# A change to a kernel

A Trainium2 kernel in raw Bass. Each change is traced through the code before it is run; then its result is given, and at the end why.

## The inputs

From the reference program:

~~~python
kernel_name = 'mk_macaron_d2_jaxref_r8_84f7f8'
~~~

The reference program's inputs, by name, type and shape:

~~~text
L0_attn_x: float32 [2, 1024, 128]
L0_attn_Wq: float32 [128, 128]
L0_attn_Wk: float32 [128, 128]
L0_attn_Wv: float32 [128, 128]
L0_attn_Wo: float32 [128, 128]
L0_attn_Wg: float32 [16, 128]
L0_attn_bg: float32 [16]
L0_ffn_Wr: float32 [128, 8]
L0_ffn_br: float32 [8]
L0_ffn_W1: float32 [8, 128, 128]
L0_ffn_b1: float32 [8, 128]
L0_ffn_W2: float32 [8, 128, 128]
L0_ffn_b2: float32 [8, 128]
L1_attn_Wq: float32 [128, 128]
L1_attn_bq: float32 [128]
L1_attn_Wk: float32 [128, 128]
L1_attn_bk: float32 [128]
L1_attn_Wv: float32 [128, 128]
L1_attn_bv: float32 [128]
L1_attn_gamma: float32 [128]
L1_attn_beta: float32 [128]
L1_ffn_Wr: float32 [128, 8]
L1_ffn_W1: float32 [8, 128, 512]
L1_ffn_b1: float32 [8, 512]
L1_ffn_W2: float32 [8, 512, 128]
L1_ffn_b2: float32 [8, 128]
~~~

## The kernel

This version passes the check below. Parts that the changes do not touch are left out, as marked.

~~~python
from contextlib import ExitStack
import concourse.bass as bass
from concourse import mybir
ALU = mybir.AluOpType
ACT = mybir.ActivationFunctionType
AX = mybir.AxisListType
F32 = mybir.dt.float32
BF16 = mybir.dt.bfloat16
U32 = mybir.dt.uint32
I32 = mybir.dt.int32
P = 128
B, S = 2, 1024
N = B * S
T = N // P
TB = S // P
E = 8
CAP = N // E
F1 = 512
FB = F1 // P
NT = T + E - 1
H, DH = 16, 8
EPS = 1e-5
QSCALE = DH ** -0.5
BIG = 65536.0
WB = F1 + FB * P + FB
NG = H // 4
GR = B * NG
PAIRS = 9
KQ = PAIRS * DH
MR = 96
Q3R = 3
HQ = TB // 2
NPT = 8
MI = 2
LEAD = 3
NBB = 3
STEPS = [(0, j) for j in range(TB)] + [(1, j) for j in range(TB) ]
NS = len(STEPS)
COLS = {}
def _columns():
    at = 0
    for name, width in (
        ("ident", P), ("tri", P), ("r8", P), ("r16", P), ("e256", P), ("jt", P), ("ti", NT * E),
        ("f0_wr", E), ("f0_br", E), ("f0_b1", E), ("f1_wr", E), ("a0_bg", 1), ("a1_bq", 1), ("a1_bk", 1),
        ("f0_w1", E * P), ("f0_w2", E * P), ("f0_b2", E * P),
        ("a0_wq", P), ("a0_wk", P), ("a0_wg", P), ("a0_wv", DH * P), ("a0_wo", DH * P),
        ("a1_wq", P), ("a1_wk", P), ("a1_wv", P), ("a1_bv", P), ("a1_gamma", P), ("a1_beta", P),
    ):
        COLS[name] = (at, width)
        at += width
    return at
NCOL = _columns()
EARLY = COLS["f0_w1"][0]
FFN0 = COLS["a0_wq"][0]
def head_of(group, g):
    u, ab = (group % NG) // 2, group % 2
    return 8 * u + 2 * g + ab
def attention_turns():
    turns = []
    for hh in range(4 * GR):
        for i in range(TB):
            turns.append(("A", hh, i))
            if i == MI and hh >= 1:
                turns.append(("M", hh - 1, 0))
    turns.append(("M", 4 * GR - 1, 0))
    return turns
def attention_plan():
    turns = attention_turns()
    plan, at = [], 0
# ... lines 70 to 76 left out
        G, s = divmod(m, NS)
# ... lines 78 to 92 left out
def macaron_kernel(nc, x_in, params, f1_pack, f1_b2, out):
    with ExitStack() as ctx:
        def sb(name, shape, dt=F32):
            return ctx.enter_context(nc.sbuf_tensor(name, shape, dt))
        def sem(name):
            return ctx.enter_context(nc.semaphore(name))
        X = sb("X", [P, T, P])
        XN = sb("XN", [P, T, P])
        XNT = sb("XNT", [P, N])
        C = sb("C", [P, NCOL])
        TRI = sb("TRI", [P, P], BF16)
        ONES = sb("ONES", [P, P], BF16)
        IDB = sb("IDB", [P, P], BF16)
        STATS = sb("STATS", [P, T, 6])
        MV = sb("MV", [P, T, 2])
        RSTD = sb("RSTD", [P, T])
        ZERO = sb("ZERO", [P, P])
        LG = sb("LG", [P, T, E])
        LMAX = sb("LMAX", [P, T])
        EX = sb("EX", [P, T, E])
        SUM = sb("SUM", [P, T])
        GATE = sb("GATE", [P, T])
        HIT = sb("HIT", [P, T * E])
        NTH = sb("NTH", [P, T * E])
        MASK = sb("MASK", [P, E, T])
        MASKB = sb("MASKB", [P, E * T], BF16)
        INCL = sb("INCL", [P, E * T])
        POS = sb("POS", [P, E * T])
        PRD = sb("PRD", [P, E, T])
        SLOT = sb("SLOT", [P, T])
        PLACE = sb("PLACE", [P, T])
        KEPT = sb("KEPT", [P, T])
        SCAT = sb("SCAT", [P, T])
        GATH = sb("GATH", [P, T])
        EFF = sb("EFF", [P, T])
        CMP = sb("CMP", [P, E, T])
        TILES = sb("TILES", [P, E])
        ENDS = sb("ENDS", [P, E])
        BASE = sb("BASE", [P, E])
        CMP2 = sb("CMP2", [P, NT, E])
        OWNER = sb("OWNER", [P, NT])
        OWNERI = sb("OWNERI", [P, NT], I32)
        SCATI = sb("SCATI", [P, T], U32)
        GATHI = sb("GATHI", [P, T], U32)
        ARENA = sb("ARENA", [P, 32768])
        class Carve:
            def __init__(self):
                self.at = 0
            def __call__(self, *shape):
                size = 1
                for s in shape:
                    size *= s
                a = ARENA[:, self.at:self.at + size]
                self.at += size
                assert self.at <= 32768
                return a
            def bf(self, size):
                a = ARENA[:, self.at:self.at + size // 2].bitcast(BF16)
                self.at += size // 2
                assert self.at <= 32768
                return a
        WEIGHTS = 32768 - E * (WB + P)
        WT = ARENA[:, WEIGHTS:WEIGHTS + E * WB]
        B2 = ARENA[:, WEIGHTS + E * WB:32768]
        m = Carve()
        XG = m(T * P).rearrange("p (t d) -> p t d", t=T)
        YG = m(T * P).rearrange("p (t d) -> p t d", t=T)
        XS = m(NT * P).rearrange("p (t d) -> p t d", t=NT)
        XST = m(NT * P)
        EO = m(NT * P).rearrange("p (t d) -> p t d", t=NT)
        HB = m(2 * F1).rearrange("p (r f) -> p r f", r=2)
        HG = m(2 * F1).rearrange("p (r f) -> p r f", r=2)
# ... lines 165 to 167 left out
        KT = m(N)
        QT = m(N)
        GT = m(N)
        RL = m(2 * 512).rearrange("p (r n) -> p r n", r=2)
        MN = m(2 * 512).rearrange("p (r n) -> p r n", r=2)
        EXQ = m(2 * 512).rearrange("p (r n) -> p r n", r=2)
        KV = m(2 * S).rearrange("p (r n) -> p r n", r=2)
        ST = m(2 * S).rearrange("p (r n) -> p r n", r=2)
        QS = m(2 * S).rearrange("p (r n) -> p r n", r=2)
        m = Carve()
        Q3 = m.bf(Q3R * 4 * S).rearrange("p (r g n) -> p r g n", r=Q3R, g=4)
        K3 = m.bf(Q3R * 4 * S).rearrange("p (r g n) -> p r g n", r=Q3R, g=4)
        SPLIT = m.at
        PT = m(NPT * 512).rearrange("p (r n) -> p r n", r=NPT)
        MD = m(NPT * P).rearrange("p (r n) -> p r n", r=NPT)
        ZT = m(2 * S).rearrange("p (r n) -> p r n", r=2)
        assert m.at >= SPLIT + 2 * N + 3 * N // 2
        V9 = m(T * H * 9).rearrange("p (t h j) -> p t h j", t=T, h=H)
        ONE8 = m(32)
        NM = m(4 * TB).rearrange("p (r i) -> p r i", r=4)
        NMR = m(4 * TB).rearrange("p (r i) -> p r i", r=4)
        M3 = m.bf(4 * 3 * TB).rearrange("p (r c) -> p r c", r=4)
        MT = m.bf(4 * P).rearrange("p (r c) -> p r c", r=4)
        RD = m(32).rearrange("p (c g) -> p c g", g=4)
        assert m.at <= WEIGHTS
        sp0 = ARENA[:, SPLIT:SPLIT + 2 * N + 3 * N // 2]
        QF = sp0[:, 0:N]
        RF = sp0[:, N:2 * N]
        PART = sp0[:, 2 * N:2 * N + 3 * N // 2].bitcast(BF16).rearrange("p (a n) -> p a n", a=3)
        Z = XNT[:, :].rearrange("p (t d) -> p t d", t=T)
        PS = ctx.enter_context(nc.psum_tensor("PS", [P, 8, 512], F32))
        sx = nc.dram_tensor("slots_x", [NT * P, P], F32, kind="Internal").ap()
        sy = nc.dram_tensor("slots_y", [NT * P, P], F32, kind="Internal").ap()
        qd = nc.dram_tensor("q_parts", [3, P, N], BF16, kind="Internal").ap()
        kd = nc.dram_tensor("k_parts", [3, P, N], BF16, kind="Internal").ap()
        def col(name, k=None, n=None):
            at, width = COLS[name]
            if k is None:
                return C[:, at:at + width]
            return C[:, at + k:at + k + n]
        x_loaded = [sem(f"x_loaded{c}") for c in range(4)]
        early_loaded = sem("early_loaded")
        ffn0_loaded = sem("ffn0_loaded")
        rest_loaded = sem("rest_loaded")
# ... lines 212 to 214 left out
        dve_step = sem("dve_step")
        pool_step = sem("pool_step")
        act_step = sem("act_step")
        var_ready = sem("var_ready")
        std_ready = sem("std_ready")
        xn_ready = sem("xn_ready")
# ... lines 221 to 242 left out
        gathered = [sem(f"gathered{k}") for k in range(T)]
        x_updated = sem("x_updated")
        g_done = sem("g_done")
        g_ready = sem("g_ready")
# ... lines 247 to 250 left out
        qk_ready = sem("qk_ready")
        v_done = sem("v_done")
        kv_done = sem("kv_done")
        state_done = sem("state_done")
        qs_done = sem("qs_done")
        lin_used = sem("lin_used")
        lin_done = sem("lin_done")
        proj_done = sem("proj_done")
        qf_done = sem("qf_done")
        rest1_done = sem("rest1_done")
        part1_done = sem("part1_done")
        parts_done = sem("parts_done")
        parts_stored = sem("parts_stored")
        vproj_done = sem("vproj_done")
        v9_ones = sem("v9_ones")
        v9_ready = sem("v9_ready")
        ring_zeroed = sem("ring_zeroed")
        ring_loaded = [sem(f"ring_loaded{k}") for k in range(Q3R)]
        a_scores = sem("a_scores")
        a_max = sem("a_max")
        m_split = sem("m_split")
        m_turned = sem("m_turned")
        m_copied = sem("m_copied")
        m_rows = [sem(f"m_rows{k}") for k in range(4)]
        b_scores = sem("b_scores")
        b_exp = sem("b_exp")
# ... lines 277 to 286 left out
        STAGES = (("ffn0", 0, 0), ("lin", 1, None), ("ffn0", 2, 1), ("ffn1", 3, 2), ("soft", 4, None), ("ffn1", 5, 3))
        def tiles_of(kind):
            return T if kind == "ffn0" else NT
        def chunks_of(kind):
            n = tiles_of(kind)
            return [(a, min(a + 4, n)) for a in range(0, n, 4)]
        def before(k, per0, per1):
            return min(k, 2) * per0 + max(k - 2, 0) * per1
# ... lines 295 to 297 left out
        def columns(m):
            half, j = STEPS[m % NS]
            if half == 0:
                return 4 * P, (P * j if j < HQ else None)
            return 4 * P, (P * (j - HQ) if j >= HQ else None)
        def masked_before(m):
            return 4 * (2 * HQ * (m // NS) + sum(columns(k)[1] is not None for k in range(m % NS)))
        def head_number(hh):
            G, g = divmod(hh, 4)
            return G // NG, head_of(G, g)
        block = ctx.enter_context(nc.Block())
        @block.sync
        def _(sp):
            for a in range(0, T, 4):
                sp.dma_start(X[:, a:a + 4, :], x_rows[:, a:a + 4, :]).then_inc(x_loaded[a // 4], 16)
            sp.dma_start(C[:, 0:EARLY], params[:, 0:EARLY]).then_inc(early_loaded, 16)
            sp.dma_start(C[:, EARLY:FFN0], params[:, EARLY:FFN0]).then_inc(ffn0_loaded, 16)
            sp.dma_start(C[:, FFN0:NCOL], params[:, FFN0:NCOL]).then_inc(rest_loaded, 16)
            sp.wait_ge(zero_made, 1)
            for t in range(NT):
                sp.dma_start(sx_rows[:, t, :], ZERO[:, :]).then_inc(zeroed, 16)
            for e in range(E):
                sp.dma_start(WT[:, e * WB:(e + 1) * WB], f1_pack[e]).then_inc(w_loaded, 16)
            sp.dma_start(B2[:, :], f1_b2[:, :]).then_inc(w_loaded, 16)
            def moe(kind, k):
                sp.wait_ge(scattered, 16 * T * (k + 1))
                for c, (a, b) in enumerate(chunks_of(kind)):
                    sp.dma_start(XS[:, a:b, :], sx_rows[:, a:b, :]).then_inc(xs_loaded[c], 16)
                for i in range(E if kind == "ffn0" else NT):
                    store(kind, k, i)
            def store(kind, k, i):
                sp.wait_ge(eo_copied, before(k, E, NT) + i + 1)
                a, b = (2 * i, 2 * i + 2) if kind == "ffn0" else (i, i + 1)
                sp.dma_start(sy_rows[:, a:b, :], EO[:, a:b, :]).then_inc(eo_stored, 16)
            def soft():
                for w, dst in enumerate((qd, kd)):
                    sp.wait_ge(parts_done, w + 1)
                    for a in range(3):
                        sp.dma_start(dst[a], PART[:, a, :]).then_inc(parts_stored, 16)
                sp.wait_ge(parts_stored, 96)
                sp.wait_ge(ring_zeroed, 3)
                def load_group(G):
                    b, ring = G // NG, G % Q3R
                    u, ab = (G % NG) // 2, G % 2
                    for a in range(3):
                        for c in range(3):
                            row = (3 * a + c) * DH
                            for dst, src, part in ((Q3, qd, a), (K3, kd, c)):
                                v = src[part].rearrange("(u g s d) n -> u s d g n", u=2, g=4, s=2)
                                sp.dma_start(dst[row:row + DH, ring, :, :], v[u, ab, :, :, b * S:(b + 1) * S]
                                             ).then_inc(ring_loaded[ring], 16)
                for G in range(Q3R):
                    load_group(G)
                for x in plan:
                    if x[0] == "M":
                        hh = x[1]
                        G, g = divmod(hh, 4)
                        sp.wait_ge(m_copied, hh + 1)
                        for r in range(3):
                            sp.dma_start(Q3[MR + r:MR + r + 1, G % Q3R, g, :].rearrange("o (i n) -> o i n", i=TB),
                                         MT[r * TB:(r + 1) * TB, hh % 4, :]).then_inc(m_rows[hh % 4], 16)
                    if x[0] == "V" and x[1] % NS == NS - 1:
                        G = x[1] // NS
                        if G + Q3R < GR:
                            sp.wait_ge(pv_done, NS * (G + 1))
                            load_group(G + Q3R)
            for kind, ln, k in STAGES:
                if kind in ("ffn0", "ffn1"):
# ... lines 366 to 368 left out
            for t in range(T):
                sp.wait_ge(x_updated, T * 3 + t + 1)
                sp.dma_start(out_rows[:, t, :], X[:, t, :]).then_inc(out_stored, 16)
            sp.wait_ge(out_stored, 16 * T)
        @block.tensor
        def _(pe):
            ident = col("ident")
            def norm_turned(ln, kind):
                wr = col("f0_wr" if kind == "ffn0" else "f1_wr")
                def logits(c):
                    pe.wait_ge(xt_copied, 4 * ln + c + 1)
                    for t in range(4 * c, 4 * c + 4):
                        i = nc.tensor.matmul(PS[:, 2, t * E:(t + 1) * E], XNT[:, t * P:(t + 1) * P], wr,
                                             start=True, stop=True)
                    return i
                for c in range(T // 4):
                    pe.wait_ge(xn_ready, T * ln + 4 * c + 4)
                    if 4 * ln + c >= 2:
                        pe.wait_ge(xt_copied, 4 * ln + c - 1)
# ... lines 388 to 401 left out
                def turn(c):
                    a, b = chunks[c]
                    pe.wait_ge(xs_loaded[c], 16 * (k + 1 if c < 4 else k - 1))
                    if c >= 2:
                        pe.wait_ge(xs_copied, nb + c - 1)
                    for t in range(a, b):
                        i = nc.tensor.transpose(PS[:, c % 2, (t - a) * P:(t - a + 1) * P], XS[:, t, :], ident)
                    i.then_inc(xs_turned, 1)
# ... lines 410 to 412 left out
                    def up(e):
                        pe.wait_ge(xs_copied, nb + e // 2 + 1)
                        if e >= 2:
                            pe.wait_ge(hid_active, base + e - 1)
                        nc.tensor.matmul(PS[:, 4 + e % 2, 0:CAP], w1[:, e * P:(e + 1) * P],
                                         XST[:, e * CAP:(e + 1) * CAP], start=True, stop=True).then_inc(hid_done, 1)
                    def down(e):
                        pe.wait_ge(hid_active, base + e + 1)
                        if e >= 2:
                            pe.wait_ge(eo_copied, base + e - 1)
                        for s in range(2):
                            i = nc.tensor.matmul(PS[:, 6 + e % 2, s * P:(s + 1) * P],
                                                 HG[:, e % 2, s * P:(s + 1) * P],
                                                 w2[:, e * P:(e + 1) * P], start=True, stop=True)
                        i.then_inc(eo_done, 1)
# ... lines 428 to 452 left out
                def down1(i):
                    pe.wait_ge(hid_active, base + i + 1)
                    if i >= 2:
                        pe.wait_ge(eo_copied, base + i - 1)
                    o = PS[:, 6 + i % 2, 0:P]
                    for f in range(FB):
                        ins = nc.tensor.matmul(o, HG[:, i % 2, f * P:(f + 1) * P],
                                               WT[:, bass.ds(owner[i] * WB + F1 + f * P, P)], start=(f == 0),
                                               stop=(f == FB - 1))
                    ins.then_inc(eo_done, 1)
# ... lines 463 to 471 left out
            def linear(ln):
# ... lines 473 to 486 left out
                def values(n):
                    b, j = divmod(n, DH)
                    if n >= 2:
                        pe.wait_ge(kv_done, n - 1)
                    for c in range(2):
                        i = nc.tensor.matmul(PS[:, 2 * (n % 2) + c, :], col("a0_wv", j * P, P),
                                             XNT[:, b * S + c * 512:b * S + (c + 1) * 512], start=True, stop=True)
                    i.then_inc(v_done, 1)
                def project(n):
                    b, j = divmod(n, DH)
                    pe.wait_ge(qs_done, n + 1)
                    for t in range(TB):
                        i = nc.tensor.matmul(PS[:, 4 + 2 * b + t // 4, (t % 4) * P:(t % 4 + 1) * P],
                                             QS[:, n % 2, t * P:(t + 1) * P], col("a0_wo", j * P, P),
                                             start=(j == 0 and t % 4 == 0), stop=(j == DH - 1),
                                             skip_group_check=True)
                    i.then_inc(lin_used, 1)
                values(0)
                values(1)
                for n in range(B * DH):
                    project(n)
                    if n + 2 < B * DH:
                        values(n + 2)
            def soft(ln):
                pe.wait_ge(xt_copied, 4 * ln + 4)
                for n in range(8):
                    w, c = n // 4, n % 4
                    if n >= 4:
                        pe.wait_ge(qf_done, n - 3)
                    nc.tensor.matmul(PS[:, n % 4, :], col(("a1_wq", "a1_wk")[w]),
                                     XNT[:, c * 512:(c + 1) * 512], start=True, stop=True).then_inc(proj_done, 1)
                for c in range(4):
                    for t in range(4 * c, 4 * c + 4):
                        i = nc.tensor.matmul(PS[:, 4 + c, (t % 4) * P:(t % 4 + 1) * P],
                                             XNT[:, t * P:(t + 1) * P], col("a1_wv"), start=True, stop=True)
                    i.then_inc(vproj_done, 1)
                pe.wait_ge(qf_done, 8)
                pe.wait_ge(v9_ready, 4)
                def wait_slot(n):
                    if n < 2:
                        return
                    kind, k, i = turns[n - 2]
                    if kind == "A":
                        pe.wait_ge(a_max, k * TB + i + 1)
                    elif kind == "M":
                        pe.wait_ge(m_copied, k + 1)
                    else:
                        pe.wait_ge(z_scaled, 2 * k + i + 1)
                for x in plan:
                    kind, k, i = x
                    if kind in "AMT":
                        n = turn_number[x]
                        slot = 2 * (n % 2)
                        wait_slot(n)
                    if kind == "A":
                        G, g = divmod(k, 4)
                        if i == 0 and g == 0:
                            pe.wait_ge(ring_loaded[G % Q3R], 16 * 18 * (G // Q3R + 1))
                        for c in range(2):
                            ins = nc.tensor.matmul(PS[:, slot + c, :], Q3[0:KQ, G % Q3R, g, i * P:(i + 1) * P],
                                                   K3[0:KQ, G % Q3R, g, c * 512:(c + 1) * 512],
                                                   start=True, stop=True)
                        ins.then_inc(a_scores, 1)
                    elif kind == "M":
                        pe.wait_ge(m_split, k + 1)
                        o = PS[0:3 * TB, slot, 0:P // 2].bitcast(BF16)
                        nc.tensor.transpose(o, M3[:, k % 4, :], IDB[:, :]).then_inc(m_turned, 1)
                    elif kind == "T":
                        pe.wait_ge(z_copied, 4 * (k + 1))
                        for c in range(8 * i, 8 * i + 8):
                            src = ZT[:, :, :].rearrange("p a (r c) -> p c a r", c=16)[:, c]
                            ins = nc.tensor.transpose(PS[:, slot + (c % 8) // 4, (c % 4) * P:(c % 4 + 1) * P],
                                                      src, ident)
                        ins.then_inc(z_turned, 1)
                    elif kind == "B":
                        G, st = divmod(k, NS)
                        half, j = STEPS[st]
                        if st == 0:
                            pe.wait_ge(m_rows[i], 48 * (G + 1))
                        n = 4 * k + i
                        if n >= NBB:
                            pe.wait_ge(b_exp, n - NBB + 1)
                        w = columns(k)[0]
                        nc.tensor.matmul(PS[:, 4 + n % NBB, 0:w], K3[0:MR + 3, G % Q3R, i, j * P:(j + 1) * P],
                                         Q3[0:MR + 3, G % Q3R, i, half * 512:half * 512 + w], start=True, stop=True
                                         ).then_inc(b_scores, 1)
                    else:
                        G, st = divmod(k, NS)
                        half, j = STEPS[st]
                        w, diag = columns(k)
                        if st in (0, TB) and 2 * G + half >= 1:
                            pe.wait_ge(z_copied, 2 * G + half)
                        pe.wait_ge(b_exp, 4 * (k + 1))
                        parts = []
# ... lines 581 to 616 left out
        def _(act):
            stds = 0
            def std(c):
                nonlocal stds
                stds += 1
                act.wait_ge(var_ready, stds)
                r = RSTD[:, 4 * c:4 * c + 4]
                nc.scalar.activation(r, r, ACT.Sqrt).then_inc(std_ready, 1)
            def norm_turned(ln, after_soft):
                for c in range(T // 4):
                    if after_soft:
                        std(c)
                    std(c)
                    act.wait_ge(xt_turned, 4 * ln + c + 1)
                    nc.scalar.copy(XNT[:, c * 512:(c + 1) * 512], PS[:, c % 2, :]).then_inc(xt_copied, 1)
            def moe(kind, k):
                act.wait_ge(lg_ready, k + 1)
                nc.scalar.activation(EX[:, :, :], LG[:, :, :], ACT.Exp).then_inc(ex_ready, 1)
                chunks = chunks_of(kind)
                nb = before(k, len(chunks_of("ffn0")), len(chunks_of("ffn1")))
                def copy_turned(c):
                    a, b = chunks[c]
                    act.wait_ge(xs_turned, nb + c + 1)
                    nc.scalar.copy(XST[:, a * P:b * P], PS[:, c % 2, 0:(b - a) * P]).then_inc(xs_copied, 1)
                copy_turned(0)
                copy_turned(1)
                base = before(k, E, NT)
                if kind == "ffn0":
                    for e in range(E):
                        if e % 2 == 0 and e // 2 + 2 < len(chunks):
                            copy_turned(e // 2 + 2)
                        act.wait_ge(hid_done, base + e + 1)
                        if e >= 2:
                            act.wait_ge(eo_done, base + e - 1)
                        nc.scalar.activation(HG[:, e % 2, 0:CAP], PS[:, 4 + e % 2, 0:CAP], ACT.Relu,
                                             bias=col("f0_b1", e, 1)).then_inc(hid_active, 1)
                    return
                act.wait_ge(w_loaded, 16 * (E + 1))
                act.wait_ge(owner_ready, k - 1)
                def copy_w1(i):
                    owner = act.value_load(OWNERI[0:1, i:i + 1], min_val=0, max_val=E - 1)
                    if i >= 2:
                        act.wait_ge(hid_done, base + i - 1)
                    nc.scalar.copy(W1[:, i % 2, :], WT[:, bass.ds(owner * WB, F1)]).then_inc(w1_copied, 1)
                copy_w1(0)
                for i in range(NT):
                    if i + 1 < NT:
                        copy_w1(i + 1)
                    if i % 4 == 0 and i // 4 + 2 < len(chunks):
                        copy_turned(i // 4 + 2)
                    act.wait_ge(hid_biased, (k - 2) * NT + i + 1)
                    if i >= 2:
                        act.wait_ge(eo_done, base + i - 1)
                    nc.scalar.activation(HG[:, i % 2, :], HB[:, i % 2, :], ACT.Gelu).then_inc(hid_active, 1)
            def linear():
                for c in range(4):
                    act.wait_ge(g_done, c + 1)
                    nc.scalar.activation(GT[:, c * 512:(c + 1) * 512], PS[:, c, :], ACT.Sigmoid,
                                         bias=col("a0_bg")).then_inc(g_ready, 1)
                for n in range(8):
                    w = n % 2
                    scale = (1.0, QSCALE)[w]
                    act.wait_ge(qk_done, n + 1)
                    if n >= 2:
                        act.wait_ge(qk_ready, n - 1)
                    nc.scalar.activation(RL[:, n % 2, :], PS[:, 4 + n % 4, :], ACT.Relu,
                                         scale=scale).then_inc(relu_done, 1)
                    act.wait_ge(min_done, n + 1)
                    nc.scalar.activation(EXQ[:, n % 2, :], MN[:, n % 2, :], ACT.Exp,
                                         scale=scale).then_inc(exq_done, 1)
            def soft():
                for n in range(8):
                    w, c = n // 4, n % 4
                    act.wait_ge(proj_done, n + 1)
                    if w == 1:
                        act.wait_ge(parts_stored, 48)
                    qf = QF[:, c * 512:(c + 1) * 512]
                    first = nc.scalar.activation(qf, PS[:, n % 4, :], ACT.Identity,
                                                 bias=col(("a1_bq", "a1_bk")[w]))
                    if w == 1:
                        first.then_inc(qf_done, 1)
                        continue
                    first.then_inc(act_step, 1)
                    act.wait_ge(act_step, n + 1)
                    nc.scalar.activation(qf, qf, ACT.Copy, scale=S ** -0.5).then_inc(qf_done, 1)
                act.wait_ge(ring_zeroed, 3)
                for x in plan:
                    kind, k, i = x
                    if kind == "M":
                        act.wait_ge(m_turned, k + 1)
                        if k >= 4:
                            act.wait_ge(m_rows[k % 4], 48 * (k // 4))
                        slot = 2 * (turn_number[x] % 2)
                        nc.scalar.copy(MT[0:3 * TB, k % 4, :], PS[0:3 * TB, slot, 0:P // 2].bitcast(BF16)
                                       ).then_inc(m_copied, 1)
                    elif kind == "B":
                        n = 4 * k + i
                        act.wait_ge(b_scores, n + 1)
                        if k >= NPT // 4:
                            act.wait_ge(pv_done, k - NPT // 4 + 1)
                        w = columns(k)[0]
                        nc.scalar.activation(PT[:, n % NPT, 0:w], PS[:, 4 + n % NBB, 0:w], ACT.Exp).then_inc(b_exp, 1)
                    elif kind == "V" and k % NS in (TB - 1, NS - 1):
                        G, half = k // NS, int(k % NS == NS - 1)
                        act.wait_ge(pv_done, k + 1)
                        if G >= 2:
                            act.wait_ge(z_turned, 2 * (G // 2))
                        nc.scalar.copy(ZT[:, G % 2, half * 512:(half + 1) * 512], PS[:, 7, :]).then_inc(z_copied, 1)
            for kind, ln, k in STAGES:
                norm_turned(ln, ln == 5)
# ... lines 727 to 733 left out
        def _(dve):
            steps = [0]
            def link(ins):
                steps[0] += 1
                ins.then_inc(dve_step, 1)
                dve.wait_ge(dve_step, steps[0])
            stds = 0
            def stats(src, t):
                return nc.vector.bn_stats(STATS[:, t, :], src[:, t, :])
            def norm(c, last_stats):
                nonlocal stds
                link(last_stats)
                for t in range(4 * c, 4 * c + 4):
                    last = nc.vector.bn_aggr(MV[:, t, :], STATS[:, t, :])
                link(last)
                r = RSTD[:, 4 * c:4 * c + 4]
                nc.vector.tensor_scalar(r, MV[:, 4 * c:4 * c + 4, 1], EPS, None, ALU.add).then_inc(var_ready, 1)
                stds += 1
                dve.wait_ge(std_ready, stds)
                link(nc.vector.reciprocal(r, r))
            def normed(before_norm):
                for c in range(T // 4):
                    norm(c, before_norm(c))
                    for t in range(4 * c, 4 * c + 4):
                        nc.vector.tensor_scalar(XN[:, t, :], X[:, t, :], MV[:, t, 0:1], RSTD[:, t:t + 1],
                                                ALU.subtract, ALU.mult).then_inc(xn_ready, 1)
            def after_load(c):
                dve.wait_ge(x_loaded[c], 16)
                for t in range(4 * c, 4 * c + 4):
                    last = stats(X, t)
                return last
            def add_expert(k, t):
                dve.wait_ge(gathered[t], 16 * (k + 1))
                nc.vector.scalar_tensor_tensor(out=X[:, t, :], in0=YG[:, t, :], scalar=EFF[:, t:t + 1],
                                               in1=X[:, t, :], op0=ALU.mult, op1=ALU.add).then_inc(x_updated, 1)
            def after_moe(k, c):
                for t in range(4 * c, 4 * c + 4):
                    add_expert(k, t)
                    if t > 4 * c:
                        dve.wait_ge(x_updated, T * k + t)
                        stats(X, t - 1)
                dve.wait_ge(x_updated, T * k + t + 1)
                return stats(X, t)
            def after_linear(c):
                dve.wait_ge(lin_used, DH * (c // 2 + 1))
                xt = X[:, 4 * c:4 * c + 4, :]
                link(nc.vector.tensor_tensor(xt, xt, PS[:, 4 + c, :].rearrange("p (t d) -> p t d", t=4), ALU.add))
                for t in range(4 * c, 4 * c + 4):
                    last = stats(X, t)
                return last
# ... lines 784 to 803 left out
            def over_e(a):
                return a.rearrange("p (t e) -> p e t", e=E)
            def moe(kind, k):
# ... lines 807 to 814 left out
                nc.vector.tensor_tensor(LG[:, :, :], LG[:, :, :], LMAX[:, :].unsqueeze(2).to_broadcast([P, T, E]),
                                        ALU.subtract).then_inc(lg_ready, 1)
                dve.wait_ge(lg_ready, k + 1)
                link(nc.vector.tensor_scalar(HIT[:, :], LG[:, :, :].rearrange("p t e -> p (t e)"), -(2.0 ** -25), None,
# ... lines 819 to 886 left out
                    def biased(i):
                        owner[i] = dve.value_load(OWNERI[0:1, i:i + 1], min_val=0, max_val=E - 1)
                        dve.wait_ge(hid_done, base + i + 1)
                        if i >= 2:
                            dve.wait_ge(hid_active, base + i - 1)
                        b1 = WT[:, bass.ds(owner[i] * WB + F1 + FB * P, FB)].unsqueeze(2).to_broadcast([P, FB, P])
                        nc.vector.tensor_tensor(HB[:, i % 2, :].rearrange("p (f n) -> p f n", f=FB),
                                                PS[:, 4 + i % 2, :].rearrange("p (f n) -> p f n", f=FB), b1,
                                                ALU.add).then_inc(hid_biased, 1)
# ... lines 896 to 902 left out
            def linear():
# ... lines 904 to 915 left out
                dve.wait_ge(g_ready, 4)
                for n in range(B * DH):
                    b, j = divmod(n, DH)
                    dve.wait_ge(v_done, n + 1)
                    if n >= 2:
                        dve.wait_ge(state_done, n - 1)
                    ps = PS[:, 2 * (n % 2):2 * (n % 2) + 2, :].rearrange("p c n -> p (c n)")
                    nc.vector.tensor_tensor(KV[:, n % 2, :], KT[:, b * S:(b + 1) * S], ps, ALU.mult
                                            ).then_inc(kv_done, 1)
                    dve.wait_ge(kv_done, n + 1)
                    if n >= 2:
                        dve.wait_ge(qs_done, n - 1)
                    nc.vector.tensor_tensor_scan(ST[:, n % 2, :], GT[:, b * S:(b + 1) * S], KV[:, n % 2, :], 0.0,
                                                 ALU.mult, ALU.add).then_inc(state_done, 1)
            def soft():
                for w in range(2):
                    dve.wait_ge(qf_done, 4 * w + 4)
                    if w == 1:
                        dve.wait_ge(parts_stored, 48)
                    link(nc.vector.tensor_copy(PART[:, 0, :], QF[:, :]))
                    link(nc.vector.tensor_tensor(RF[:, :], QF[:, :], PART[:, 0, :], ALU.subtract))
                    link(nc.vector.tensor_copy(PART[:, 1, :], RF[:, :]))
                    nc.vector.tensor_tensor(PART[:, 2, :], RF[:, :], PART[:, 1, :], ALU.subtract
                                            ).then_inc(parts_done, 1)
                    dve.wait_ge(parts_done, w + 1)
                dve.wait_ge(v9_ones, 1)
                for c in range(4):
                    dve.wait_ge(vproj_done, c + 1)
                    nc.vector.tensor_tensor(
                        V9[:, 4 * c:4 * c + 4, :, 0:DH],
                        PS[:, 4 + c, :].rearrange("p (t h j) -> p t h j", t=4, h=H),
                        col("a1_bv").rearrange("p (h j) -> p h j", h=H).unsqueeze(1).to_broadcast([P, 4, H, DH]),
                        ALU.add).then_inc(v9_ready, 1)
                z_steps = 0
                for x in plan:
                    kind, k, i = x
                    if kind == "A":
                        slot = 2 * (turn_number[x] % 2)
                        dve.wait_ge(a_scores, k * TB + i + 1)
                        if k >= 4 and i == 0:
                            dve.wait_ge(m_split, k - 3)
                        nc.vector.tensor_reduce(NM[:, k % 4, i:i + 1],
                                                PS[:, slot:slot + 2, :].rearrange("p b n -> p (b n)"),
                                                AX.X, ALU.max, negate=True).then_inc(a_max, 1)
                    elif kind == "T":
                        slot = 2 * (turn_number[x] % 2)
                        dve.wait_ge(z_turned, 2 * k + i + 1)
                        tile0 = 4 * k
                        zz = Z[:, tile0:tile0 + 4, 64 * i:64 * i + 64].rearrange("p g (c j) -> p c g j", j=DH)
                        ps = PS[:, slot:slot + 2, :].rearrange("p b (c g w) -> p (b c) g w", g=4, w=32)
                        if 2 * k + i >= 1:
                            dve.wait_ge(z_scaled, 2 * k + i)
                        link(nc.vector.reciprocal(RD[:, :, :], ps[:, :, :, 8]))
                        nc.vector.tensor_tensor(zz, ps[:, :, :, 0:DH],
                                                RD[:, :, :].unsqueeze(3).to_broadcast([P, 8, 4, DH]),
                                                ALU.mult).then_inc(z_scaled, 1)
            dve.wait_ge(early_loaded, 16)
            nc.vector.tensor_copy(TRI[:, :], col("tri")).then_inc(consts_made, 1)
            nc.vector.tensor_copy(IDB[:, :], col("ident")).then_inc(consts_made, 1)
            nc.vector.memset(ONES[:, :], 1.0).then_inc(consts_made, 1)
            before_norm = after_load
            for kind, ln, k in STAGES:
# ... lines 978 to 982 left out
                    def before_norm(c, k=k):
                        return after_moe(k, c)
# ... lines 985 to 993 left out
        def _(pool):
            def moe(kind, k):
                pool.wait_ge(index_ready, k + 1)
                src = XG if kind == "ffn0" else XN
                slots = tiles_of(kind) * P
                for t in range(T):
                    if kind == "ffn0":
                        pool.wait_ge(xg_ready, T * k + t + 1)
                    pool.indirect_dma_start(sx[0:slots, :], bass.IndirectOffsetOnAxis(ap=SCATI[:, t:t + 1], axis=0),
                                            src[:, t, :], None, bounds_check=slots - 1, oob_is_err=False
                                            ).then_inc(scattered, 16)
                pool.wait_ge(eo_stored, 16 * before(k + 1, E, NT))
                for t in range(T):
                    pool.indirect_dma_start(YG[:, t, :], None, sy[0:slots, :],
                                            bass.IndirectOffsetOnAxis(ap=GATHI[:, t:t + 1], axis=0),
                                            bounds_check=slots - 1, oob_is_err=False).then_inc(gathered[t], 16)
            def linear():
                pool.wait_ge(qk_ready, 8)
                for n in range(B * DH):
                    b = n // DH
                    pool.wait_ge(state_done, n + 1)
                    if n >= 2:
                        pool.wait_ge(lin_used, n - 1)
                    nc.gpsimd.tensor_tensor(QS[:, n % 2, :], QT[:, b * S:(b + 1) * S], ST[:, n % 2, :], ALU.mult
                                            ).then_inc(qs_done, 1)
            def soft():
                pool.wait_ge(xn_ready, T * 5)
                nc.gpsimd.memset(V9[:, :, :, :], 1.0).then_inc(v9_ones, 1)
                nc.gpsimd.memset(ONE8[:, :], 0.0).then_inc(pool_step, 1)
                nc.gpsimd.memset(Q3[:, :, :, :], 0.0).then_inc(ring_zeroed, 1)
                nc.gpsimd.memset(K3[:, :, :, :], 0.0).then_inc(pool_step, 1)
                pool.wait_ge(pool_step, 2)
                nc.gpsimd.memset(ONE8[:, 8:9], 1.0).then_inc(ring_zeroed, 1)
                pool.wait_ge(ring_zeroed, 2)
                nc.gpsimd.memset(K3[MR:P, :, :, :], 1.0).then_inc(ring_zeroed, 1)
                pool.wait_ge(ring_zeroed, 3)
                step = 2
                def then(ins):
                    nonlocal step
                    step += 1
                    ins.then_inc(pool_step, 1)
                    pool.wait_ge(pool_step, step)
                last = 4 * GR - 1
                for x in plan:
                    kind, k, i = x
                    if (kind == "A" and k >= 1 and i == 1) or (kind == "M" and k == last):
                        hh = k - 1 if kind == "A" else k
                        pool.wait_ge(a_max, (hh + 1) * TB)
                        if hh >= 4:
                            pool.wait_ge(m_turned, hh - 3)
                        nm, rest, m3 = NM[:, hh % 4, :], NMR[:, hh % 4, :], M3[:, hh % 4, :]
                        then(nc.gpsimd.tensor_copy(m3[:, 0:TB], nm))
                        then(nc.gpsimd.tensor_tensor(rest, nm, m3[:, 0:TB], ALU.subtract))
                        then(nc.gpsimd.tensor_copy(m3[:, TB:2 * TB], rest))
                        nc.gpsimd.tensor_tensor(m3[:, 2 * TB:3 * TB], rest, m3[:, TB:2 * TB], ALU.subtract
                                                ).then_inc(m_split, 1)
                    if kind == "B":
                        _, diag = columns(k)
                        if diag is None:
                            continue
                        n = 4 * k + i
                        pool.wait_ge(b_exp, n + 1)
                        nc.gpsimd.affine_select(out=MD[:, n % NPT, :], in_=PT[:, n % NPT, diag:diag + P],
                                                compare_op=ALU.is_ge, fill=0.0, base=0, pattern=[[-1, P]],
                                                channel_multiplier=1).then_inc(b_masked, 1)
            nc.gpsimd.memset(ZERO[:, :], 0.0).then_inc(zero_made, 1)
            pool.wait_ge(zeroed, 16 * NT)
            for kind, ln, k in STAGES:
                if kind in ("ffn0", "ffn1"):
# ... lines 1063 to 1067 left out
def kernel(**inputs):
# ... lines 1069 to 1074 left out
    def rows(v):
        return np.broadcast_to(v.reshape(1, -1), (P, v.size))
    k, q = np.arange(P)[:, None], np.arange(P)[None, :]
    w1, w2 = g["L1_ffn_W1"], g["L1_ffn_W2"]
    part = {
        "ident": (k == q).astype(f), "tri": (k <= q).astype(f),
        "r8": rows((np.arange(P) % E != 0).astype(f)), "r16": rows((np.arange(P) % T != 0).astype(f)),
        "e256": rows((np.arange(P) // T * CAP).astype(f)), "jt": rows((np.arange(P) % T * P).astype(f)),
        "ti": rows((np.arange(NT * E) // E).astype(f)),
        "f0_wr": g["L0_ffn_Wr"], "f0_br": rows(g["L0_ffn_br"]), "f0_b1": g["L0_ffn_b1"].T,
# ... lines 1085 to 1106 left out
    args = [nc.dram_tensor(n, a.shape, F32, kind="ExternalInput").ap() for n, a in arrays.items()]
    args.append(nc.dram_tensor("out_dram", (N, P), F32, kind="ExternalOutput").ap())
# ... lines 1109 to 1112 left out
~~~

## The check

Each version is built for the chip and then run in the instruction-level simulator with its race detector on. The run must end, and the outputs must be finite and agree with the reference within bounds. A version can fail by a data race, a semaphore race, a deadlock, NaN or inf, wrong values, a read of memory that it has not written, or a refusal by the build. The simulator fills memory that was never written with NaN and refuses most reads of bytes that still belong to an earlier tile.

## Change 1, to the kernel above

~~~diff
--- before.py
+++ after.py
@@ -27,7 +27,7 @@
 GR = B * NG
 PAIRS = 9
 KQ = PAIRS * DH
-MR = 96
+MR = KQ
 Q3R = 3
 HQ = TB // 2
 NPT = 8
@@ -183,6 +183,7 @@
         ZT = m(2 * S).rearrange("p (r n) -> p r n", r=2)
         assert m.at >= SPLIT + 2 * N + 3 * N // 2
         V9 = m(T * H * 9).rearrange("p (t h j) -> p t h j", t=T, h=H)
+        BQS = m(1)
         ONE8 = m(32)
         NM = m(4 * TB).rearrange("p (r i) -> p r i", r=4)
         NMR = m(4 * TB).rearrange("p (r i) -> p r i", r=4)
@@ -190,16 +191,17 @@
         MT = m.bf(4 * P).rearrange("p (r c) -> p r c", r=4)
         RD = m(32).rearrange("p (c g) -> p c g", g=4)
         assert m.at <= WEIGHTS
-        sp0 = ARENA[:, SPLIT:SPLIT + 2 * N + 3 * N // 2]
-        QF = sp0[:, 0:N]
-        RF = sp0[:, N:2 * N]
-        PART = sp0[:, 2 * N:2 * N + 3 * N // 2].bitcast(BF16).rearrange("p (a n) -> p a n", a=3)
+        QF, RF, PART = [], [], []
+        for at in (SPLIT, 0):
+            QF.append(ARENA[:, at:at + N])
+            RF.append(ARENA[:, at + N:at + 2 * N])
+            PART.append(ARENA[:, at + 2 * N:at + 2 * N + 3 * N // 2].bitcast(BF16).rearrange("p (a n) -> p a n", a=3))
         Z = XNT[:, :].rearrange("p (t d) -> p t d", t=T)
         PS = ctx.enter_context(nc.psum_tensor("PS", [P, 8, 512], F32))
         sx = nc.dram_tensor("slots_x", [NT * P, P], F32, kind="Internal").ap()
         sy = nc.dram_tensor("slots_y", [NT * P, P], F32, kind="Internal").ap()
-        qd = nc.dram_tensor("q_parts", [3, P, N], BF16, kind="Internal").ap()
-        kd = nc.dram_tensor("k_parts", [3, P, N], BF16, kind="Internal").ap()
+        qd = nc.dram_tensor("q_parts", [H, 3, DH, N], BF16, kind="Internal").ap()
+        kd = nc.dram_tensor("k_parts", [H, 3, DH, N], BF16, kind="Internal").ap()
         def col(name, k=None, n=None):
             at, width = COLS[name]
             if k is None:
@@ -257,14 +259,14 @@
         lin_done = sem("lin_done")
         proj_done = sem("proj_done")
         qf_done = sem("qf_done")
-        rest1_done = sem("rest1_done")
-        part1_done = sem("part1_done")
+        part0_done = sem("part0_done")
         parts_done = sem("parts_done")
-        parts_stored = sem("parts_stored")
+        parts_stored = [sem(f"parts_stored{b}") for b in range(B)]
         vproj_done = sem("vproj_done")
         v9_ones = sem("v9_ones")
         v9_ready = sem("v9_ready")
-        ring_zeroed = sem("ring_zeroed")
+        ones_loaded = sem("ones_loaded")
+        one8_made = sem("one8_made")
         ring_loaded = [sem(f"ring_loaded{k}") for k in range(Q3R)]
         a_scores = sem("a_scores")
         a_max = sem("a_max")
@@ -330,23 +332,31 @@
                 a, b = (2 * i, 2 * i + 2) if kind == "ffn0" else (i, i + 1)
                 sp.dma_start(sy_rows[:, a:b, :], EO[:, a:b, :]).then_inc(eo_stored, 16)
             def soft():
-                for w, dst in enumerate((qd, kd)):
-                    sp.wait_ge(parts_done, w + 1)
+                for n in range(2 * B):
+                    b, w = divmod(n, 2)
+                    sp.wait_ge(parts_done, 2 * (n + 1))
+                    half = slice(b * S, (b + 1) * S)
                     for a in range(3):
-                        sp.dma_start(dst[a], PART[:, a, :]).then_inc(parts_stored, 16)
-                sp.wait_ge(parts_stored, 96)
-                sp.wait_ge(ring_zeroed, 3)
+                        sp.dma_start((qd, kd)[w][:, a, :, half], PART[w][:, a, half]).then_inc(parts_stored[b], 16)
+                for b in range(B):
+                    sp.wait_ge(parts_stored[b], 6 * 16)
                 def load_group(G):
                     b, ring = G // NG, G % Q3R
                     u, ab = (G % NG) // 2, G % 2
-                    for a in range(3):
-                        for c in range(3):
-                            row = (3 * a + c) * DH
-                            for dst, src, part in ((Q3, qd, a), (K3, kd, c)):
-                                v = src[part].rearrange("(u g s d) n -> u s d g n", u=2, g=4, s=2)
-                                sp.dma_start(dst[row:row + DH, ring, :, :], v[u, ab, :, :, b * S:(b + 1) * S]
-                                             ).then_inc(ring_loaded[ring], 16)
-                for G in range(Q3R):
+                    heads = slice(8 * u + ab, 8 * u + ab + 7, 2)
+                    for c in range(3):
+                        row = 3 * DH * c
+                        q = qd[heads, :, :, b * S:(b + 1) * S].rearrange("g a d n -> (a d) g n")
+                        sp.dma_start(Q3[row:row + 3 * DH, ring, :, :], q).then_inc(ring_loaded[ring], 16)
+                        k = kd[heads, c, :, b * S:(b + 1) * S].rearrange("g d n -> d g n")
+                        for a in range(3):
+                            sp.dma_start(K3[row + DH * a:row + DH * (a + 1), ring, :, :], k
+                                         ).then_inc(ring_loaded[ring], 16)
+                load_group(0)
+                for r in range(3):
+                    sp.dma_start(K3[MR + r:MR + r + 1, :, :, :].rearrange("o r g n -> o (r g n)"),
+                                 ONES[0:Q3R * 4 * S // P, :]).then_inc(ones_loaded, 16)
+                for G in range(1, Q3R):
                     load_group(G)
                 for x in plan:
                     if x[0] == "M":
@@ -510,7 +520,7 @@
             def soft(ln):
                 pe.wait_ge(xt_copied, 4 * ln + 4)
                 for n in range(8):
-                    w, c = n // 4, n % 4
+                    c, w = 2 * (n // 4) + n % 2, n // 2 % 2
                     if n >= 4:
                         pe.wait_ge(qf_done, n - 3)
                     nc.tensor.matmul(PS[:, n % 4, :], col(("a1_wq", "a1_wk")[w]),
@@ -522,6 +532,7 @@
                     i.then_inc(vproj_done, 1)
                 pe.wait_ge(qf_done, 8)
                 pe.wait_ge(v9_ready, 4)
+                pe.wait_ge(one8_made, 1)
                 def wait_slot(n):
                     if n < 2:
                         return
@@ -541,7 +552,7 @@
                     if kind == "A":
                         G, g = divmod(k, 4)
                         if i == 0 and g == 0:
-                            pe.wait_ge(ring_loaded[G % Q3R], 16 * 18 * (G // Q3R + 1))
+                            pe.wait_ge(ring_loaded[G % Q3R], 16 * 12 * (G // Q3R + 1))
                         for c in range(2):
                             ins = nc.tensor.matmul(PS[:, slot + c, :], Q3[0:KQ, G % Q3R, g, i * P:(i + 1) * P],
                                                    K3[0:KQ, G % Q3R, g, c * 512:(c + 1) * 512],
@@ -563,6 +574,7 @@
                         half, j = STEPS[st]
                         if st == 0:
                             pe.wait_ge(m_rows[i], 48 * (G + 1))
+                            pe.wait_ge(ones_loaded, 48)
                         n = 4 * k + i
                         if n >= NBB:
                             pe.wait_ge(b_exp, n - NBB + 1)
@@ -685,21 +697,17 @@
                     nc.scalar.activation(EXQ[:, n % 2, :], MN[:, n % 2, :], ACT.Exp,
                                          scale=scale).then_inc(exq_done, 1)
             def soft():
+                act.wait_ge(v9_ones, 1)
+                nc.scalar.activation(BQS[:, :], col("a1_bq"), ACT.Copy, scale=S ** -0.5).then_inc(act_step, 1)
+                act.wait_ge(act_step, 1)
                 for n in range(8):
-                    w, c = n // 4, n % 4
+                    c, w = 2 * (n // 4) + n % 2, n // 2 % 2
+                    four = slice(c * 512, (c + 1) * 512)
                     act.wait_ge(proj_done, n + 1)
-                    if w == 1:
-                        act.wait_ge(parts_stored, 48)
-                    qf = QF[:, c * 512:(c + 1) * 512]
-                    first = nc.scalar.activation(qf, PS[:, n % 4, :], ACT.Identity,
-                                                 bias=col(("a1_bq", "a1_bk")[w]))
-                    if w == 1:
-                        first.then_inc(qf_done, 1)
-                        continue
-                    first.then_inc(act_step, 1)
-                    act.wait_ge(act_step, n + 1)
-                    nc.scalar.activation(qf, qf, ACT.Copy, scale=S ** -0.5).then_inc(qf_done, 1)
-                act.wait_ge(ring_zeroed, 3)
+                    nc.scalar.activation(QF[w][:, four], PS[:, n % 4, :], ACT.Identity,
+                                         bias=(BQS[:, :], col("a1_bk"))[w], scale=(S ** -0.5, 1.0)[w]).then_inc(qf_done, 1)
+                    act.wait_ge(qf_done, n + 1)
+                    nc.scalar.copy(PART[w][:, 0, four], QF[w][:, four]).then_inc(part0_done, 1)
                 for x in plan:
                     kind, k, i = x
                     if kind == "M":
@@ -928,16 +936,14 @@
                     nc.vector.tensor_tensor_scan(ST[:, n % 2, :], GT[:, b * S:(b + 1) * S], KV[:, n % 2, :], 0.0,
                                                  ALU.mult, ALU.add).then_inc(state_done, 1)
             def soft():
-                for w in range(2):
-                    dve.wait_ge(qf_done, 4 * w + 4)
-                    if w == 1:
-                        dve.wait_ge(parts_stored, 48)
-                    link(nc.vector.tensor_copy(PART[:, 0, :], QF[:, :]))
-                    link(nc.vector.tensor_tensor(RF[:, :], QF[:, :], PART[:, 0, :], ALU.subtract))
-                    link(nc.vector.tensor_copy(PART[:, 1, :], RF[:, :]))
-                    nc.vector.tensor_tensor(PART[:, 2, :], RF[:, :], PART[:, 1, :], ALU.subtract
+                for n in range(8):
+                    c, w = 2 * (n // 4) + n % 2, n // 2 % 2
+                    four = slice(c * 512, (c + 1) * 512)
+                    dve.wait_ge(part0_done, n + 1)
+                    link(nc.vector.tensor_tensor(RF[w][:, four], QF[w][:, four], PART[w][:, 0, four], ALU.subtract))
+                    link(nc.vector.tensor_copy(PART[w][:, 1, four], RF[w][:, four]))
+                    nc.vector.tensor_tensor(PART[w][:, 2, four], RF[w][:, four], PART[w][:, 1, four], ALU.subtract
                                             ).then_inc(parts_done, 1)
-                    dve.wait_ge(parts_done, w + 1)
                 dve.wait_ge(v9_ones, 1)
                 for c in range(4):
                     dve.wait_ge(vproj_done, c + 1)
@@ -1017,17 +1023,12 @@
                     nc.gpsimd.tensor_tensor(QS[:, n % 2, :], QT[:, b * S:(b + 1) * S], ST[:, n % 2, :], ALU.mult
                                             ).then_inc(qs_done, 1)
             def soft():
-                pool.wait_ge(xn_ready, T * 5)
-                nc.gpsimd.memset(V9[:, :, :, :], 1.0).then_inc(v9_ones, 1)
+                pool.wait_ge(x_updated, T * 3)
+                nc.gpsimd.memset(V9[:, :, :, DH:DH + 1], 1.0).then_inc(v9_ones, 1)
                 nc.gpsimd.memset(ONE8[:, :], 0.0).then_inc(pool_step, 1)
-                nc.gpsimd.memset(Q3[:, :, :, :], 0.0).then_inc(ring_zeroed, 1)
-                nc.gpsimd.memset(K3[:, :, :, :], 0.0).then_inc(pool_step, 1)
-                pool.wait_ge(pool_step, 2)
-                nc.gpsimd.memset(ONE8[:, 8:9], 1.0).then_inc(ring_zeroed, 1)
-                pool.wait_ge(ring_zeroed, 2)
-                nc.gpsimd.memset(K3[MR:P, :, :, :], 1.0).then_inc(ring_zeroed, 1)
-                pool.wait_ge(ring_zeroed, 3)
-                step = 2
+                pool.wait_ge(pool_step, 1)
+                nc.gpsimd.memset(ONE8[:, DH:DH + 1], 1.0).then_inc(one8_made, 1)
+                step = 1
                 def then(ins):
                     nonlocal step
                     step += 1
~~~

### Trace

1. The hunks in order.
 - `MR = KQ` moves the maximum rows from partition 96 to 72.
 - `BQS = m(1)` is carved after V9.
 - QF, RF and PART become pairs at SPLIT and at 0.
 - `qd`, `kd` become `[H, 3, DH, N]`.
 - Semaphores: `part0_done`, `parts_stored[b]`, `ones_loaded` and `one8_made` arrive; `ring_zeroed`, `rest1_done` and `part1_done` go.
 - SP: stores per batch, 12 loads per group, three DMAs of ones into K3.
 - PE: new projection order, new waits, count 12.
 - ACT: BQS, one activation per chunk, then a copy to part 0.
 - DVE: chunked splitting.
 - Pool: earlier start, narrower V9 memset, no ring memsets.

2. Carving. Q3 is 3*4*1024/2 = 6144 words and K3 ends at 12288 = SPLIT. PT 4096, MD 1024 and ZT 2048 end at 19456, equal to SPLIT + 7168. V9 (2304) ends at 21760, BQS at 21761, ONE8 at 21793. NM 32, NMR 32, M3 48, MT 256 and RD 32 end at 22193. WEIGHTS = 32768 - 8*1156 = 23520. It fits, and every carve still starts on a whole 4-byte word.

3. The pair at 0: QF[1] is 0..2048, RF[1] 2048..4096, PART[1] 4096..7168, the last 1024 words inside K3. Can ring loads land on live parts? SP loads nothing before `sp.wait_ge(parts_stored[b], 6 * 16)` for both b. Its stores follow `parts_done` 2, 4, 6, 8, the last one after DVE's final chunk. All readers are finished.

4. Older tenants of 0..7168: XG of the second MoE, and YG, XS and XST of the third MoE. ACT writes QF[1] only after `proj_done`, and PE projects after `xt_copied` of this stage, which needs `xn_ready`, which DVE raises after `add_expert` has read YG. XST and XS were read by PE for experts whose results had already been gathered. Linear's printed buffers ended a stage earlier.

5. Chunk order. `c, w = 2 * (n // 4) + n % 2, n // 2 % 2` gives n=0..7: (0,0),(1,0),(0,1),(1,1),(2,0),(3,0),(2,1),(3,1), the same on PE, ACT and DVE. SP's store n=0 (b0, w0) needs chunks 0 and 1 and waits `parts_done` 2; n=3 (b1, w1) waits 8. Chunks c=0,1 are columns 0..1023, exactly `half` of b=0. PE's bank n%4 at n=4 waits `qf_done` 1, meaning ACT has read bank 0.

6. ACT. BQS waits on `act_step` 1 before use as bias. `a1_bq` lies before `f0_w1`, so it is in the EARLY load, as is `f0_b1`, which ACT already read. scale*x + scale*b with scale 1/32 equals the old (x+b)/32. The copy into part 0 waits `qf_done` n+1, and DVE waits `part0_done` n+1, which covers both QF and part 0. The two DVE intermediates go through `link`; the third operation only raises `parts_done`, and the next chunk touches other columns.

7. Does a store map rows correctly? `qd[:, a, :, half]` runs h, d, n, and partition h*8+d matches. Shapes are [16,8,1024] against [128,1024]. The passing kernel already pairs [1,8,128] with [8,128] in the `m_rows` DMA, so equal element order with unequal rank has been accepted in that form; merging 16*8 is a small remaining unknown of the builder.

8. Loads. heads is 8u+ab, +2, +4, +6, which matches `head_of`; for u=1, ab=1 it is 9, 11, 13, 15. For c, Q3 rows 24c+8a+d take q part a and K3 rows 24c+8a+d take k part c. All nine pairs appear once. (a d) merges since the a step is DH*N. Rows reach 48+24 = 72. DMAs: 3 + 9 = 12 per group, matching `16 * 12`. The group G+3 reload still waits `pv_done` of G, so each `ring_loaded` has no overlapping increments.

9. Rows 72..95 are no longer zeroed. Who reads them? The A matmuls read 0:72. The B matmuls read 0:75: K3 rows 72..74 come from the ones DMAs, and Q3 rows 72..74 from `m_rows`. ONES[0:96,:] holds 12288 bf16, equal to 3*4*1024. Three DMAs give 48, and PE waits `ones_loaded` 48 before the first B matmul. Later loads stop at row 71, so the ones persist. Both operands start at partition 0; the DMA targets at partitions 72..74 need no quadrant start that the Trainium skill states.

10. ONES is written by DVE's early memset, long before DVE's waited chain that ends in `parts_done`; SP's ones DMAs follow that. Its explicit consumers are in left-out lines, so the transitive wait there is not printed, though DVE completes many waited instructions after it.

11. Pool starts at `x_updated` 48 instead of `xn_ready` 80. V9, BQS and ONE8 sit at 19456 and above. The printed linear buffers end at 15360 if their carve starts at zero; MoE's HG ends at 14976, with W1 in the left-out lines taking about 1024 more. No tenant overlaps. DVE writes V9 columns 0:8 while Pool writes column 8, so all nine are defined, and PE waits `v9_ready` 4, reached after `v9_ones`. The two ONE8 memsets are separated by `pool_step` 1; PE waits `one8_made`. `step = 1` makes the first `then` wait for 2, which is the right count.

12. Removed `ring_zeroed` waits on ACT and SP. ACT's PT writes overlap QF[0] and RF[0], and ZT overlaps PART[0]. PT follows `b_scores`, which follows `ring_loaded`, which follows all stores. MT lies outside the overlap. Pool's MD follows `b_exp`. The Q3 maximum rows of a new group follow `m_copied`, which depends on that group's A matmuls, loaded after the earlier `pv_done`. No cycle appears: ACT's wait on `v9_ones` depends only on the previous MoE update.

13. Weighing: the riskiest access is the pair at 0 lying under the Q3/K3 rings, closed by SP's two waits for 96 before `load_group(0)`. The unzeroed rows are closed by `MR = KQ` together with `ones_loaded`. What remains is builder acceptance of the reshaped DMA operands and the stepped head slice. The forecast is a pass.

Verdict before the run: it passes the check (chance of passing: 86 in 100).

### Result

The version passed the check.

## Why change 1 passed

A near version failed with a data race:

~~~text
RaceCondition: Single-core race (core 0)
WRITE(ARENA) without proper synchronization with prior op WRITE(ARENA) that updates ones_loaded to 16, but this WRITE only waited on ones_loaded >= 0. The prior op is SDMA packets on HWDGE queue of SP (qSPDynamicHW) engines 0,1,2,3,4,5,6,7,8,9,10,11,12,13,14,15 (#92 on engine 0).
Prior Instruction I-188 :  SP DMACopy wait:S[x_updated]>=48 out=[dt.bfloat16@ARENA_set+4730880:[[65536, 1], [128, 96], [1, 128]]] in=[dt.bfloat16@ONES_set:[[128, 96], [1, 1], [1, 128]]] queue=qSPDynamicHW mode=Copy oob_is_err=True cce_op=AluOpType.bypass single_packet=False ant_dge_precooked=False  update:S[ones_loaded]+=16
[cut]
~~~

From that version to this one:

~~~diff
--- before.py
+++ after.py
@@ -333,8 +333,4 @@
                 sp.dma_start(sy_rows[:, a:b, :], EO[:, a:b, :]).then_inc(eo_stored, 16)
             def soft():
-                sp.wait_ge(x_updated, 3 * T)
-                for r in range(3):
-                    sp.dma_start(K3[MR + r:MR + r + 1, :, :, :].rearrange("o r g n -> o (r g n)"),
-                                 ONES[0:Q3R * 4 * S // P, :]).then_inc(ones_loaded, 16)
                 for n in range(2 * B):
                     b, w = divmod(n, 2)
@@ -357,5 +353,9 @@
                             sp.dma_start(K3[row + DH * a:row + DH * (a + 1), ring, :, :], k
                                          ).then_inc(ring_loaded[ring], 16)
-                for G in range(Q3R):
+                load_group(0)
+                for r in range(3):
+                    sp.dma_start(K3[MR + r:MR + r + 1, :, :, :].rearrange("o r g n -> o (r g n)"),
+                                 ONES[0:Q3R * 4 * S // P, :]).then_inc(ones_loaded, 16)
+                for G in range(1, Q3R):
                     load_group(G)
                 for x in plan:
@@ -533,5 +533,4 @@
                 pe.wait_ge(qf_done, 8)
                 pe.wait_ge(v9_ready, 4)
-                pe.wait_ge(ones_loaded, 48)
                 pe.wait_ge(one8_made, 1)
                 def wait_slot(n):
@@ -576,4 +575,5 @@
                         if st == 0:
                             pe.wait_ge(m_rows[i], 48 * (G + 1))
+                            pe.wait_ge(ones_loaded, 48)
                         n = 4 * k + i
                         if n >= NBB:
~~~

The easiest place to break is the second staging set at word 0 of ARENA. `PART[1]` covers words 4096 to 7168 and K3 starts at 6144, so part 2 of the k split (6144 to 7168) lies on K3's first 1024 words, on all partitions. Rows 72 to 74 of K3 must hold ones from `ONES`.

DVE's last write there raises `parts_done` to 8. SP waits for it, stores, and waits `sp.wait_ge(parts_stored[b], 6 * 16)` for both b. Only then come `load_group(0)` and the ones DMAs, and `pe.wait_ge(ones_loaded, 48)` precedes the first B matmul.

The near version issued those DMAs after only `x_updated` 48. I-188 writes at offset 4730880 = 72*65536 + 12288 in bf16 elements, which is partition 72, word 6144: the first ones row. The message shows a later ARENA write that waited on `ones_loaded >= 0`. The later instruction is cut off; likely it is DVE's write of `PART[w][:, 2, four]` with w = 1, which would also overwrite the ones (not run on a chip). The rule, from the message, is that a write over bytes of an earlier DMA write needs an ordering behind that DMA's completion; moving the DMAs behind the stores reverses the pair and orders it through `parts_done` and `parts_stored`.

The trace in hindsight. The forecast was right. Step 3 decided it, with step 13: part 2 of the k split lies under K3, and the two waits for 96 come first. Step 3 tested the ring loads only; the ones DMAs, the subject of the near version's race, were not placed against `PART[1]`, though the same waits cover them.

Step 4 is false in "Linear's printed buffers ended a stage earlier": STAGES puts "lin" at index 1 and "soft" at 4, three stages apart; the conclusion stands.

Step 10 rested on an order from the `ONES` memset to SP through `parts_done`, step 11 on the left-out W1 carve. The pass settles for the checker these two and the builder doubt of steps 7 and 13 about reshaped DMA operands.

To carry over. When staging buffers are moved under a region that also receives constants by DMA, check the constant's write against every staging write and read of those bytes, as well as against its final consumer.
